# A change to a kernel

A Trainium2 kernel in raw Bass. Each change is traced through the code before it is run; then its result is given, and at the end why.

## The inputs

The reference program's inputs, by name, type and shape:

~~~text
L0_attn_hidden_states: float32 [4, 256, 256]
L0_attn_w_qkv: float32 [768, 256]
L0_attn_q_norm_w: float32 [256]
L0_attn_k_norm_w: float32 [256]
L0_attn_w_o: float32 [256, 256]
L0_ffn_w_up_q: int32 [1024, 256]
L0_ffn_w_up_scale: float32 [1024, 4]
L0_ffn_b_up: float32 [1024]
L0_ffn_w_up_lora_a: float32 [256, 16]
L0_ffn_w_up_lora_b: float32 [16, 1024]
L0_ffn_w_down_q: int32 [256, 1024]
L0_ffn_w_down_scale: float32 [256, 16]
L0_ffn_b_down: float32 [256]
L0_ffn_w_down_lora_a: float32 [1024, 16]
L0_ffn_w_down_lora_b: float32 [16, 256]
L1_attn_W_xproj: float32 [160, 256]
L1_attn_b_xproj: float32 [160]
L1_attn_W_dt: float32 [256, 128]
L1_attn_b_dt: float32 [256]
L1_attn_A_log: float32 [256, 16]
L1_ffn_ln1_w: float32 [256]
L1_ffn_ln2_w: float32 [256]
L1_ffn_Wq: float32 [256, 4096]
L1_ffn_Wk: float32 [256, 512]
L1_ffn_Wv: float32 [256, 512]
L1_ffn_Wo: float32 [4096, 256]
L1_ffn_Wr: float32 [256, 32]
L1_ffn_expert_bias: float32 [32]
L1_ffn_Wg: float32 [32, 256, 128]
L1_ffn_Wu: float32 [32, 256, 128]
L1_ffn_Wd: float32 [32, 128, 256]
L1_ffn_Wsg: float32 [256, 128]
L1_ffn_Wsu: float32 [256, 128]
L1_ffn_Wsd: float32 [128, 256]
~~~

## The kernel

This version passes the check below. Parts that the changes do not touch are left out, as marked.

~~~python
from contextlib import ExitStack
import numpy as np
import concourse.bass as bass
from concourse import mybir
F32 = mybir.dt.float32
F32R = mybir.dt.float32r
BF16 = mybir.dt.bfloat16
I32 = mybir.dt.int32
ALU = mybir.AluOpType
ACT = mybir.ActivationFunctionType
AX = mybir.AxisListType
ds = bass.ds
P = 128
B, S, D = 4, 256, 256
T = B * S
NT = T // P
KD = D // P
HALF = T // 2
TH = NT // 2
# ... lines 20 to 24 left out
DR, NS = 128, 16
NH1, KVH1, HD1 = 32, 4, 128
REP1 = NH1 // KVH1
NE, TOPK, FI = 32, 8, 128
class Count:
    def __init__(self, eng, sem):
        self.eng, self.sem, self.n = eng, sem, 0
    def add(self, ins):
        ins.then_inc(self.sem, 1)
        self.n += 1
    def settle(self):
        self.eng.wait_ge(self.sem, self.n)
# ... lines 37 to 43 left out
class Norm:
    def __init__(self, core, tag, sb, eps, weight=None, twice=None, rms=False, plain=None, z=None):
        self.c, self.eps, self.weight, self.twice, self.rms, self.plain, self.z = core, eps, weight, twice, rms, plain, z
        sem = core.sem
        self.own = sem(f"{tag}_stats_written")
# ... lines 49 to 61 left out
    def vector(self, dve, x, arrived=None, meanwhile=None):
        own = self.count = Count(dve, self.own)
        halves = [slice(h * TH, (h + 1) * TH) for h in range(2)]
        for h, ts in enumerate(halves):
# ... lines 66 to 69 left out
            for t in range(h * TH, (h + 1) * TH):
                dve.wait_ge(self.own, own.n - TH + 1)
# ... lines 72 to 82 left out
        scale = self.rs
        if self.twice is not None:
# ... lines 85 to 91 left out
            scale = self.rs2
# ... lines 93 to 112 left out
    def low(self, dve):
        for n, (half, k) in enumerate((h, k) for h in range(2) for k in range(KD)):
# ... lines 115 to 119 left out
            elif self.weight is not None:
                dve.scalar_tensor_tensor(self.c.xt_l[:, k, cols], bank, self.weight[:, k:k + 1],
                                         f(self.c.xt_h[:, k, cols]), ALU.mult, ALU.subtract).then_inc(self.lo_ready, 1)
# ... lines 123 to 125 left out
    def gpsimd(self, pool):
        for n in range(2 if self.twice is None else 4):
            ts = slice(n % 2 * TH, (n % 2 + 1) * TH)
            to, src = ((self.rs, self.ve), (self.rs2, self.ve2))[n // 2]
            pool.wait_ge(self.var_ready, n + 1)
            pool.tensor_tensor(to[:, ts], src[:, ts], self.c.neg_half[:, 0:TH], ALU.pow).then_inc(self.rstd_ready, 1)
    def tensor(self, pe, y=None):
        for half in range(2):
# ... lines 134 to 139 left out
    def scalar(self, act):
        for n, (half, k) in enumerate((h, k) for h in range(2) for k in range(KD)):
            act.wait_ge(self.turned, half + 1)
            cols = slice(half * HALF, half * HALF + HALF)
            scale = 1.0 if self.weight is None else self.weight[:, k:k + 1]
            act.activation(self.c.xt_h[:, k, cols], self.c.psum[:, 2 * half + k, :], ACT.Copy,
                           scale=scale).then_inc(self.hi_ready, 1)
    def ready(self, eng, half):
        eng.wait_ge(self.lo_ready, KD * (half + 1))
# ... lines 149 to 151 left out
        self.sem = lambda name: ctx.enter_context(nc.semaphore(name))
        sb = lambda name, shape, dt: ctx.enter_context(nc.sbuf_tensor(name, shape, dt))
        self.psum = ctx.enter_context(nc.psum_tensor("psum", [P, 8, 512], F32))
# ... lines 155 to 157 left out
        self.ident = sb("ident", [P, P], F32)
# ... lines 159 to 163 left out
        sb = lambda name, shape, dt: ctx.enter_context(self.nc.sbuf_tensor(name, shape, dt))
# ... lines 165 to 167 left out
def windowed_attention(core, x_in, w_qkv_t, q_norm_w, k_norm_w, w_o_t, consts, ffn):
    nc, sem, psum = core.nc, core.sem, core.psum
    QK = 2 * D
    BANDS = 3 * P
    FH = P // HD0
    scope, sb = core.stage()
    with scope:
# ... lines 175 to 206 left out
        pool_own = sem("a_pool_written")
# ... lines 208 to 234 left out
        QKB, VB, TURNB = (4, 5), (6, 7), (0, 1, 2, 3)
# ... lines 236 to 272 left out
        with nc.Block() as block:
            @block.sync
            def _(sp):
                for t in range(NT):
                    sp.dma_start(core.x[:, t, :], x_in[t * P:(t + 1) * P, :]).then_inc(loaded_x[t // TH], 16)
                sp.dma_start(core.ident[:], consts["ident"]).then_inc(loaded_c, 16)
# ... lines 279 to 289 left out
            def _(act):
# ... lines 291 to 293 left out
                act.activation(w_h[:], w_raw[:], ACT.Copy).then_inc(w_hi, 1)
                act.activation(wo_h[:], wo_raw[:], ACT.Copy).then_inc(w_hi, 1)
                act.wait_ge(zeroed, 1)
                norm.scalar(act)
                for t in range(NT):
# ... lines 299 to 305 left out
                    act.activation(qk[:, t, :], psum[:, QKB[t % 2], :], ACT.Copy).then_inc(qk_out, 1)
                    for par in range(2):
                        to, src = (a.rearrange("p (h c r) -> p h c r", c=2, r=HD0)[:, :, par, :]
                                   for a in (v[:, par, t, :], psum[:, VB[t % 2], 0:D]))
                        act.activation(to, src, ACT.Copy).then_inc(v_out, 1)
                for t in range(NT):
                    act.wait_ge(qk_turned, t + 1)
                    act.activation(qk_t[:, :, :, t * P:(t + 1) * P],
                                   psum[:, TURNB[t % 4], :].rearrange("p (a k n) -> p a k n", a=2, k=KD),
                                   ACT.Copy).then_inc(qkt_out, 1)
# ... lines 316 to 322 left out
                def turn(b, j):
                    act.wait_ge(p_turned, NH0 * b + (j + 1))
                    act.activation(pt[:, j % 2, :], psum[:, PTURN[j % 2], 0:BANDS], ACT.Copy).then_inc(p_out, 1)
                def finish(b, ft):
                    act.wait_ge(pv_done, 2 * b + (ft + 3))
                    act.activation(core.xt_h[:, ft, ds(b * S, S)], psum[:, PV[ft], 0:S], ACT.Copy).then_inc(o_hi, 1)
                run(act, dict(softmax=softmax, turn=turn, finish=finish))
            @block.gpsimd
            def _(pool):
                pool.memset(core.neg_half[:], -0.5).then_inc(pool_own, 1)
# ... lines 333 to 335 left out
                pool.wait_ge(pool_own, 1)
# ... lines 337 to 339 left out
                def stage_qk(b, n):
                    ft, n = n // 4, n % 4
                    at = ft * FH + n * 2
                    if n == 0:
                        pool.wait_ge(scored, 8 * b + (4 * ft + 4))
                        pool.tensor_copy(ks[:, ft, :], qk_t[:, 1, ft, ds(b * S, S)]).then_inc(qk_staged, 1)
                    rows = head_rows[:, n * 2:n * 2 + 2].rearrange("p (h n) -> p h n", n=1)
                    pool.tensor_tensor(qs[:, at:at + 2, :], qk_t[:, 0, ft:ft + 1, ds(b * S, S)].to_broadcast([P, 2, S]),
                                       rows.to_broadcast([P, 2, S]), ALU.mult).then_inc(qk_staged, 1)
# ... lines 349 to 353 left out
                for half in range(2):
                    cols = slice(half * NT, (half + 1) * NT)
                    pool.wait_ge(msq_ready, half + 1)
# ... lines 357 to 370 left out
            def _(dve):
# ... lines 372 to 374 left out
                for t in range(2):
                    for n in range(2):
                        scale = HD0 ** -0.5 if n == 0 else 1.0
# ... lines 378 to 385 left out
                def rope(t):
                    if t % TH == 0:
                        dve.wait_ge(rqk_ready, t // TH + 1)
                    if t >= 2:
                        dve.wait_ge(roped, t - 1)
                    for n in range(2):
                        src = qk[:, t, n * D:(n + 1) * D]
                        scale = rqk[:, 2 * t + n:2 * t + n + 1]
# ... lines 394 to 401 left out
                for t in range(NT + TH):
                    if t < NT:
                        if t % TH == TH - 1:
                            half = t // TH
                            cols = slice(half * NT, (half + 1) * NT)
                            dve.wait_ge(qk_out, 3 * (half + 1) * TH)
# ... lines 408 to 426 left out
                def finish(b, ft):
                    dve.wait_ge(o_hi, 2 * b + (ft + 1))
                    at = (slice(None), ft, ds(b * S, S))
                    dve.tensor_tensor(core.xt_l[at], psum[:, PV[ft], 0:S], f(core.xt_h[at]), ALU.subtract).then_inc(o_lo, 1)
# ... lines 431 to 436 left out
            def _(pe):
# ... lines 438 to 443 left out
                for t in range(NT):
                    norm.ready(pe, t // TH)
# ... lines 446 to 448 left out
                    cols = slice(t * P, (t + 1) * P)
# ... lines 450 to 456 left out
                for t in range(NT):
# ... lines 458 to 460 left out
                    for n in range(4):
                        ins = pe.transpose(psum[:, TURNB[t % 4], n * P:(n + 1) * P], qk[:, t, n * P:(n + 1) * P],
                                           core.ident[:])
# ... lines 464 to 466 left out
                def scores(b, n):
# ... lines 468 to 472 left out
                    for j in (2 * n, 2 * n + 1):
                        head = head_of(j)
                        for i in range(2):
                            bank = psum[:, SCORE + j % 4, i * S:i * S + (i + 1) * P]
                            pe.matmul(bank, qs[:, head, i * P:(i + 1) * P], ks[:, ft, 0:(i + 1) * P], start=True,
                                      stop=False, skip_group_check=True)
                            ins = pe.matmul(bank, core.ident_bf[:], mask[:, i * P:(2 * i + 1) * P], start=False,
                                            stop=True, skip_group_check=True)
                    ins.then_inc(scored, 1)
                def turn(b, j):
                    pe.wait_ge(p_normed, NH0 * b + (j + 1))
                    for i in range(3):
                        ins = pe.transpose(psum[:, PTURN[j % 2], i * P:(i + 1) * P], prob[:, j % 4, i * P:(i + 1) * P],
                                           core.ident[:])
                    ins.then_inc(p_turned, 1)
                def values(b, j):
# ... lines 489 to 493 left out
                    rows = slice(32 * p, 32 * p + 32)
                    cols = slice(ft * P + 32 * p, ft * P + 32 * p + 32)
                    bank = psum[rows, PV[ft], :]
                    pe.matmul(bank[:, 0:S], vs[:, par, 0, cols], pt[:, j % 2, 0:S], start=par == 0, stop=False,
                              skip_group_check=True)
                    ins = pe.matmul(bank[:, P:S], vs[:, par, 1, cols], pt[:, j % 2, S:], start=False, stop=par == 1,
                                    skip_group_check=True)
                    if j % FH == FH - 1:
                        ins.then_inc(pv_done, 1)
                run(pe, dict(scores=scores, turn=turn, values=values))
                pe.wait_ge(w_ready, 2)
                for t in range(NT):
# ... lines 506 to 508 left out
                    for k in range(KD):
                        ins = product(pe, psum[:, t % 4, 0:D], core.xt(k, slice(t * P, (t + 1) * P)),
                                      (wo_h[:, k, :], wo_l[:, k, :]), k == 0, k == KD - 1)
                    ins.then_inc(proj_done, 1)
class FfnWeights:
    BLOCK = 64
    def __init__(self, core, up_q_t, up_scale_t, down_q_t, down_scale_t):
# ... lines 516 to 520 left out
        self.scaled = core.sem("ffn_weights_scaled")
    def load(self, sp):
        for (q_t, scale_t), q, s in zip(self.given, (self.up_q, self.down_q), (self.up_s, self.down_s)):
            sp.dma_start(q.bitcast(I32), q_t.rearrange("(k p) n -> p k n", p=P)).then_inc(self.loaded, 16)
            blocks = P // self.BLOCK
            for n in range(scale_t.shape[0]):
                k, h = n // blocks, n % blocks
                sp.dma_start(s[h * self.BLOCK:(h + 1) * self.BLOCK, k, :],
                             scale_t[n:n + 1, :].to_broadcast([self.BLOCK, s.shape[2]])).then_inc(self.loaded, 16)
    def dequantize(self, pool):
        pool.wait_ge(self.loaded, 16 * sum(1 + scale_t.shape[0] for _, scale_t in self.given))
        for n, (q, s) in enumerate(((self.up_q, self.up_s), (self.down_q, self.down_s))):
            pool.tensor_scalar(q, q.bitcast(I32), -7.5, None, ALU.add).then_inc(self.less, 1)
            pool.wait_ge(self.less, n + 1)
            pool.tensor_tensor(s, q, s, ALU.mult).then_inc(self.scaled, 1)
def quantized_ffn(core, ffn, b_up, up_lora_a_t, up_lora_b, b_down, down_lora_a_t, down_lora_b):
    nc, sem, psum = core.nc, core.sem, core.psum
    UPC = FF // 512
    scope, sb = core.stage()
    with scope:
# ... lines 541 to 550 left out
        act_f = sb("act_f", [P, 4, HALF], F32)
        act_h, act_l = (sb(f"act_{n}", [P, KF, HALF], F32R) for n in "hl")
# ... lines 553 to 564 left out
        UPB, DOWNB = (4, 5, 6, 7), (0, 1, 2, 3)
        with nc.Block() as block:
            @block.sync
            def _(sp):
                for to, given in ((lora_ua, up_lora_a_t), (lora_ub, up_lora_b), (lora_da, down_lora_a_t),
                                  (lora_db, down_lora_b)):
                    sp.dma_start(to[:], given).then_inc(loaded_l, 16)
            @block.scalar
            def _(act):
                for to, given in ((bias_down, b_down.rearrange("(a n) -> a n", a=1).to_broadcast([P, D])),
                                  (bias_up, b_up.rearrange("(k p) -> p k", p=P))):
                    with nc.allow_non_contiguous_dma(reason="a bias of 1024 numbers"):
                        act.dma_start(to[:], given).then_inc(loaded_b, 16)
                act.wait_ge(weights, 1)
                act.activation(up_h[:], up_s, ACT.Copy).then_inc(w_hi, 1)
                norm.scalar(act)
                act.wait_ge(weights, 2)
                act.activation(down_h[:], down_s, ACT.Copy).then_inc(w_hi, 1)
# ... lines 583 to 602 left out
            def _(dve):
                def add_lora(n):
                    raw = (up_s.rearrange("p k (c n) -> p (k c) n", c=UPC), down_s.rearrange("p (g k) n -> p g (k n)", g=4))[n]
                    dve.wait_ge(ffn.scaled, n + 1)
# ... lines 607 to 619 left out
                for c in range(2):
# ... lines 621 to 624 left out
                    for t in range(c * TH, (c + 1) * TH):
                        finish(t)
            @block.tensor
            def _(pe):
# ... lines 629 to 642 left out
                for c in range(2):
                    norm.ready(pe, c)
                    for m in range(KF):
# ... lines 646 to 648 left out
                        for k in range(KD):
                            cols = slice(m * P, (m + 1) * P)
                            ins = product(pe, psum[:, UPB[n % 4], :], (up_h[:, k, cols], up_l[:, k, cols]),
                                          core.xt(k, slice(c * HALF, (c + 1) * HALF)), k == 0, k == KD - 1)
# ... lines 653 to 656 left out
                    for t in range(c * TH, (c + 1) * TH):
                        if t >= 4:
                            pe.wait_ge(x_added, t - 3)
                        cols = slice((t % TH) * P, (t % TH + 1) * P)
                        for m in range(KF):
                            if t % TH == 0:
                                pe.wait_ge(a_lo, c * KF + m + 1)
                            ins = product(pe, psum[:, DOWNB[t % 4], 0:D], (act_h[:, m, cols], act_l[:, m, cols]),
                                          (down_h[:, m, :], down_l[:, m, :]), m == 0, m == KF - 1)
                        ins.then_inc(down_done, 1)
# ... lines 667 to 673 stand in the diff
        norm = Norm(core, "ln2", sb, 1e-5, plain=norm_f)
        wx_raw = sb("wx_raw", [P, KD, DR + 2 * NS], F32)
        wx_h, wx_l = (sb(f"wx_{n}", [P, KD, DR], F32R) for n in "hl")
        wdt_raw = sb("wdt_raw", [P, D], F32)
        wdt_h, wdt_l = (sb(f"wdt_{n}", [P, D], F32R) for n in "hl")
        bias_r = sb("bias_r", [P, 1], F32)
        bias_b = sb("bias_b", [NS, 1], F32)
        bias_c = sb("bias_c", [P, NS], F32)
        bias_dt = sb("bias_dt", [P, KD], F32)
        a_raw = sb("a_raw", [P, KD, NS], F32)
        a_neg = sb("a_neg", [P, KD, NS], F32)
        dtr_f = sb("dtr_f", [P, T], F32)
        dtr_h, dtr_l = (sb(f"dtr_{n}", [P, T], F32R) for n in "hl")
        b_f = sb("b_f", [NS, T], F32)
        c_cols = sb("c_cols", [P, NT, NS], F32)
        dt = sb("dt", [P, KD, T], F32)
# ... lines 690 to 700 stand in the diff
        r_done = sem("c_dt_rank_projected")
        b_done = sem("c_b_projected")
        c_done = sem("c_c_projected")
        r_out = sem("c_dt_rank_out")
        r_hi = sem("c_dt_rank_high")
# ... lines 706 to 711 left out
        dt_done = sem("c_dt_projected")
        soft = sem("c_softplus_steps")
        dt_ready = sem("c_dt_ready")
        a_ready = sem("c_a_ready")
        decay_ready = sem("c_decay_ready")
# ... lines 717 to 726 stand in the diff
                with nc.allow_non_contiguous_dma(reason="biases"):
                    for to, given in (
                            (wx_raw[:], w_xproj_t.rearrange("(k p) n -> p k n", p=P)),
                            (wdt_raw[:], w_dt_t),
                            (bias_r[:], b_xproj[0:DR].rearrange("(p a) -> p a", a=1)),
                            (bias_b[:], b_xproj[DR:DR + NS].rearrange("(p a) -> p a", a=1)),
                            (bias_c[:], b_xproj[DR + NS:].rearrange("(a n) -> a n", a=1).to_broadcast([P, NS])),
                            (bias_dt[:], b_dt.rearrange("(k p) -> p k", p=P)),
                            (a_raw[:], a_log.rearrange("(k p) n -> p k n", p=P))):
                        sp.dma_start(to, given).then_inc(loaded, 16)
# ... lines 737 to 739 left out
                for n in range(NS):
                    if n >= BBUF:
                        sp.wait_ge(driven, KD * (n - BBUF + 1))
                    sp.dma_start(b_all[:, n % BBUF, :], b_rows[n:n + 1, :].to_broadcast([P, T]))\
                        .then_inc(b_loaded[n % BBUF], 16)
                attention.load(sp, 0)
            @block.gpsimd
# ... lines 747 to 753 stand in the diff
                own.settle()
                own.add(pool.tensor_tensor(wx_l[:], wx_raw[:, :, 0:DR], f(wx_h[:]), ALU.subtract))
                pool.tensor_tensor(wdt_l[:], wdt_raw[:], f(wdt_h[:]), ALU.subtract).then_inc(w_ready, 1)
                for half in range(2):
                    for k in range(KD):
                        cols = slice(half * HALF, (half + 1) * HALF)
                        pool.wait_ge(norm.lo_ready, 2 * half + k + 1)
                        pool.tensor_tensor(core.xt_l[:, k, cols], norm_f[:, k, cols], f(core.xt_h[:, k, cols]),
                                           ALU.subtract).then_inc(split, 1)
                for c in range(2):
                    pool.wait_ge(r_hi, c + 1)
                    cols = slice(c * HALF, (c + 1) * HALF)
                    pool.tensor_tensor(dtr_l[:, cols], dtr_f[:, cols], f(dtr_h[:, cols]), ALU.subtract).then_inc(r_lo, 1)
                for at in range(STEPS):
                    n, k = at // KD, at % KD
# ... lines 769 to 775 stand in the diff
            def _(act):
                norm.scalar(act)
                act.wait_ge(loaded, 16 * 7)
                for c in range(2):
                    act.wait_ge(b_done, c + 1)
                    act.activation(b_f[:, c * HALF:(c + 1) * HALF], psum[0:NS, BB[c], :], ACT.Identity,
                                   bias=bias_b[:]).then_inc(b_out, 1)
                for c in range(2):
                    act.wait_ge(r_done, c + 1)
                    act.activation(dtr_f[:, c * HALF:(c + 1) * HALF], psum[:, RB[c], :], ACT.Identity,
# ... lines 786 to 791 left out
                for k in range(KD):
                    act.wait_ge(soft, k + 1)
                    act.activation(t1[:, k, :], t1[:, k, :], ACT.Exp, scale=-1.0).then_inc(soft, 1)
                act.activation(a_neg[:], a_raw[:], ACT.Exp).then_inc(a_ready, 1)
                for k in range(KD):
# ... lines 797 to 829 stand in the diff
                own = norm.count
                dve.wait_ge(c_done, 1)
                dve.tensor_tensor(c_cols[:], psum[:, CB, 0:NT * NS].rearrange("p (t n) -> p t n", t=NT),
                                  bias_c[:].rearrange("p (t n) -> p t n", t=1).to_broadcast([P, NT, NS]), ALU.add)\
                    .then_inc(c_ready, 1)
                for c in range(2):
                    cols = slice(c * HALF, (c + 1) * HALF)
# ... lines 837 to 839 left out
                dve.tensor_scalar(a_neg[:], a_neg[:], -1.0, None, ALU.mult).then_inc(a_ready, 1)
                dve.wait_ge(soft, 2 * KD)
                for k in range(KD):
                    own.add(dve.tensor_scalar(dt[:, k, :], t1[:, k, :], 1.0, 1.0, ALU.add, ALU.subtract))
                own.settle()
                own.add(dve.tensor_tensor(u[:], t1[:], dt[:], ALU.subtract))
                own.settle()
                for k in range(KD):
# ... lines 848 to 853 stand in the diff
                    dve.wait_ge(soft, 2 * KD + k + 1)
# ... lines 855 to 870 stand in the diff
                                                  ALU.add))
                own.settle()
            @block.tensor
            def _(pe):
                norm.tensor(pe)
                pe.wait_ge(loaded, 16 * 7)
                for c in range(2):
                    pe.wait_ge(norm.lo_ready, KD * (c + 1))
                    for k in range(KD):
                        ins = pe.matmul(psum[0:NS, BB[c], :], wx_raw[:, k, DR:DR + NS],
                                        norm_f[:, k, c * HALF:(c + 1) * HALF], start=k == 0, stop=k == KD - 1)
                    ins.then_inc(b_done, 1)
                for t in range(NT):
                    for k in range(KD):
                        ins = pe.matmul(psum[:, CB, t * NS:(t + 1) * NS], norm_f[:, k, t * P:(t + 1) * P],
                                        wx_raw[:, k, DR + NS:], start=k == 0, stop=k == KD - 1, skip_group_check=True)
                ins.then_inc(c_done, 1)
                pe.wait_ge(w_ready, 1)
                for c in range(2):
                    pe.wait_ge(split, KD * (c + 1))
                    cols = slice(c * HALF, (c + 1) * HALF)
# ... lines 892 to 895 left out
                pe.wait_ge(r_lo, 2)
                pe.wait_ge(c_ready, 1)
                for k in range(KD):
                    for c in range(2):
                        cols = slice(c * HALF, (c + 1) * HALF)
# ... lines 901 to 927 stand in the diff
        part = lambda n, k: core.early[:, n, :].rearrange("p (k n) -> p k n", k=k)
        self.wq, self.wo, self.wkv = part(0, KD), part(1, REP1), core.early[:, 2, 0:2 * KD * HD1]\
            .rearrange("p (k n) -> p k n", k=KD)
        self.loaded = core.sem("attention_weights_loaded")
    def load(self, sp, g):
        wq, wk, wv, wo = self.given
        for to, src in ((self.wkv[:, :, 0:HD1], wk.rearrange("(k p) n -> p k n", p=P)[:, :, ds(g * HD1, HD1)]),
# ... lines 935 to 937 left out
            sp.dma_start(to, src).then_inc(self.loaded, 16)
def causal_attention(core, z, ln1_w, weights_in, consts):
    nc, sem, psum = core.nc, core.sem, core.psum
    STEPS, BANDS, QB = B * REP1, 3 * P, 4
    QC = QB * HD1
    scope, sb = core.stage()
    with scope:
# ... lines 945 to 959 left out
        k_h, k_l = (sb(f"k1_{n}", [P, 2, S], F32R) for n in "hl")
# ... lines 961 to 966 left out
        pt_h, pt_l = (sb(f"pt1_{n}", [P, 2, S], F32R) for n in "hl")
        pt_1 = sb("pt1_1", [P, 2, P], F32)
        ot_h, ot_l = (sb(f"ot1_{n}", [P, 2, S], F32R) for n in "hl")
# ... lines 970 to 996 left out
        PROJB, TURNB, SCOREB, PTURNB, PVB, WOB = (0, 1), 2, (3, 4), 5, 6, 7
# ... lines 998 to 1007 left out
        def ahead(g, m):
            return (g, m) if m < 2 * B else (g + 1, m - 2 * B)
        def ahead_b(g, b):
            return (g, b) if b < B else (g + 1, b - B)
        PIECE = 512
        PIECES = KD * 2 + 1 + REP1 // 2
        def weight_piece(n):
            if n < 2 * KD:
                return wq_h, wq_l, wq_raw, n // 2, 1, slice(n % 2 * PIECE, (n % 2 + 1) * PIECE)
            if n == 2 * KD:
                return wkv_h, wkv_l, wkv_raw, 0, KD, slice(0, 2 * HD1)
            return wo_h, wo_l, wo_raw, 2 * (n - 2 * KD - 1), 2, slice(0, D)
        def schedule(g, first, end, last):
            for n in range(first, end):
                at = lambda k: (g + (n + k) // STEPS, (n + k) % STEPS)
                own = not last or n < STEPS
                (gg, s), more = at(0), own and (not last or n // REP1 + 1 < B)
                b, r = s // REP1, s % REP1
                if own and (not last or n + 1 < STEPS):
# ... lines 1027 to 1029 left out
                if own and (not last or n + 1 < STEPS):
                    yield "peak", *at(1)
                if n >= 1 and (not last or n < STEPS + 1):
# ... lines 1033 to 1039 left out
                if n >= 2 and (not last or n < STEPS + 2):
# ... lines 1041 to 1053 left out
        def run(eng, does):
# ... lines 1055 to 1059 left out
            with eng.Fori(0, KVH1 - 1) as g:
                all_of(schedule(g, 3, STEPS + 3, False))
            all_of(schedule(KVH1 - 1, 3, STEPS + 3, True))
        with nc.Block() as block:
# ... lines 1064 to 1075 left out
            def _(act):
                def weights(g, piece):
# ... lines 1078 to 1080 left out
                    act.activation(hi[:, ds((g & 1) * raw.shape[1] + row, rows), cols], raw[:, row:row + rows, cols],
                                   ACT.Copy).then_inc(w_hi, 1)
# ... lines 1083 to 1086 left out
                def turn_q(g, m, c):
                    act.wait_ge(qk_turned, turn_index(g, m, c) + 1)
                    bank = psum[:, TURNB, :].rearrange("p (h t n) -> p h t n", h=2, t=2)
                    act.activation(q_0[:, m % 2, 2 * c:2 * c + 2, :], bank[:, :, 0, :], ACT.Copy).then_inc(first_out, 1)
                    act.activation(q_h[:, m % 2, 2 * c:2 * c + 2, :], bank[:, :, 1, :], ACT.Copy).then_inc(qk_hi, 1)
                def turn_k(g, b):
                    act.wait_ge(qk_turned, k_turn_index(g, b) + 1)
                    act.activation(k_0[:, b % 2, :], psum[:, TURNB, 0:P], ACT.Copy).then_inc(first_out, 1)
                    act.activation(k_h[:, b % 2, :], psum[:, TURNB, 0:S], ACT.Copy).then_inc(qk_hi, 1)
                def kv(g, b):
                    act.wait_ge(projected, kv_index(g, b) + 1)
                    bank = psum[:, PROJB[0], :].rearrange("p (t n) -> p t n", t=2)
                    act.activation(v_1[:, b % 2, :], bank[:, 1, HD1:], ACT.Copy).then_inc(first_out, 1)
                    act.activation(v_h[:, b % 2, :], bank[:, 0, HD1:], ACT.Copy).then_inc(v_hi, 1)
                def softmax(g, s):
                    act.wait_ge(max_ready, STEPS * g + (s + 1))
                    for i, cols in enumerate((slice(0, P), slice(P, BANDS))):
                        act.activation(prob[:, s % 2, cols], psum[:, SCOREB[s % 2], cols], ACT.Exp,
                                       bias=neg_max[:, s % 2, i:i + 1],
                                       accum_out=sums[:, s % 2, i:i + 1]).then_inc(exp_done, 1)
                def turn_probs(g, s):
                    act.wait_ge(p_turned, STEPS * g + (s + 1))
                    act.activation(pt_1[:, s % 2, :], psum[:, PTURNB, S:BANDS], ACT.Copy).then_inc(first_out, 1)
                    act.activation(pt_h[:, s % 2, :], psum[:, PTURNB, 0:S], ACT.Copy).then_inc(p_hi, 1)
                def values(g, s):
                    act.wait_ge(pv_done, STEPS * g + (s + 1))
                    act.activation(ot_h[:, s % 2, :], psum[:, PVB, 0:S], ACT.Copy).then_inc(o_hi, 1)
# ... lines 1114 to 1116 left out
            def _(pool):
                def weights(g, piece):
                    hi, lo, raw, row, rows, cols = weight_piece(piece)
                    where = ds((g & 1) * raw.shape[1] + row, rows)
                    src = raw[:, row:row + rows, cols]
                    pool.wait_ge(w_hi, PIECES * g + (piece + 1))
                    ins = pool.tensor_tensor(lo[:, where, cols], src, f(hi[:, where, cols]), ALU.subtract)
# ... lines 1124 to 1137 left out
                def kv(g, b):
# ... lines 1139 to 1141 left out
                    cols = slice(0, 2 * HD1)
                    pool.tensor_tensor(kr[:].rearrange("p t n -> p (t n)"), part_a[:, slot, cols], part_b[:, slot, cols],
                                       ALU.add).then_inc(roped, 1)
                def softmax(g, s):
                    pool.wait_ge(rden_ready, STEPS * g + (s + 1))
                    for i, cols in enumerate((slice(0, P), slice(P, BANDS))):
                        at = prob[:, s % 2, cols]
                        ins = pool.tensor_tensor(at, at, rden[:, s % 2, i:i + 1].to_broadcast([P, (i + 1) * P]), ALU.mult)
# ... lines 1150 to 1152 left out
            def _(dve):
                norm.vector(dve, core.x)
                dve.wait_ge(loaded_c, 16 * 4)
                dve.tensor_scalar(tables[:, 0], tables[:, 1], HD1 ** -0.5, None, ALU.mult).then_inc(tables_own, 1)
                dve.wait_ge(tables_own, 1)
                def rope(slot, src, kind, t, heads):
                    cos, sin = ((tables[:, kind, n, t:t + 1, :] if t is not None else tables[:, kind, n, :, :])
                                .to_broadcast([P, heads, HD1]) for n in range(2))
# ... lines 1161 to 1173 left out
                def kv(g, b):
                    index = kv_index(g, b)
                    dve.wait_ge(v_hi, B * g + (b + 1))
# ... lines 1177 to 1191 left out
                def peak(g, s):
                    dve.wait_ge(scored, STEPS * g + (s + 1))
# ... lines 1194 to 1196 left out
                    dve.wait_ge(masked, STEPS * g + (s + 1))
# ... lines 1198 to 1201 left out
                def turn_probs(g, s):
                    dve.wait_ge(p_hi, STEPS * g + (s + 1))
                    dve.tensor_tensor(pt_l[:, s % 2, :], psum[:, PTURNB, 0:S], f(pt_h[:, s % 2, :]),
                                      ALU.subtract).then_inc(p_lo, 1)
                def softmax(g, s):
                    dve.wait_ge(exp_done, 2 * STEPS * g + (2 * s + 2 + 4))
                    dve.reciprocal(rden[:, s % 2, :], sums[:, s % 2, :]).then_inc(rden_ready, 1)
                def values(g, s):
                    dve.wait_ge(o_hi, STEPS * g + (s + 1))
                    dve.tensor_tensor(ot_l[:, s % 2, :], psum[:, PVB, 0:S], f(ot_h[:, s % 2, :]),
                                      ALU.subtract).then_inc(o_lo, 1)
                def project_out(g, s):
# ... lines 1214 to 1216 left out
                    dve.wait_ge(wo_done, B * g + (b + 1))
                    dve.wait_ge(z_added, B * g + (b + 1))
# ... lines 1219 to 1224 left out
            def _(pe):
# ... lines 1226 to 1229 left out
                pe.sem_inc(z_added, B)
# ... lines 1231 to 1280 left out
                def scores(g, s):
# ... lines 1282 to 1284 left out
                    pe.wait_ge(exp_done, 2 * STEPS * g + (2 * s + 2))
                    bank = psum[:, SCOREB[s % 2], :]
                    first, second = bank[:, 0:P], bank[:, P:BANDS]
                    pe.matmul(first, q_0[:, m % 2, h % QB, :], k_0[:, b % 2, :], start=True, stop=True,
                              skip_group_check=True)
# ... lines 1290 to 1292 left out
                def turn_probs(g, s):
                    pe.wait_ge(p_normed, STEPS * g + (s + 1))
                    pe.wait_ge(p_lo, STEPS * g + (s + 1))
# ... lines 1296 to 1299 left out
                def values(g, s):
                    b = s // REP1
                    pe.wait_ge(p_lo, STEPS * g + (s + 2))
                    pe.wait_ge(o_lo, STEPS * g + (s + 1))
                    product(pe, psum[:, PVB, 0:S], (v_h[:, b % 2, :], v_l[:, b % 2, :]),
                            (pt_h[:, s % 2, :], pt_l[:, s % 2, :]), True, False, True)
                    pe.matmul(psum[:, PVB, P:S], v_1[:, b % 2, :], pt_1[:, s % 2, :], start=False, stop=True,
                              skip_group_check=True).then_inc(pv_done, 1)
                def project_out(g, s):
                    b, h = s // REP1, s % REP1
                    pe.wait_ge(o_lo, STEPS * g + (s + 2))
                    if s == 0:
                        pe.wait_ge(w_ready, 2 * g + 2)
                    if h == 0:
                        pe.wait_ge(z_added, B * g + (b + B))
# ... lines 1315 to 1323 left out
def experts(core, z, ln2_w, w_router, bias, w_gate, w_up, w_down, shared_gate, shared_up, shared_down, out):
    nc, sem, psum = core.nc, core.sem, core.psum
    scope, sb = core.stage()
    SHARED = NE
    with scope:
# ... lines 1329 to 1363 left out
        GATEB, UPB, DOWNB = 0, 2, 4
# ... lines 1365 to 1371 left out
        with nc.Block() as block:
            @block.sync
            def _(sp):
# ... lines 1375 to 1377 left out
                sp.dma_start(bias_sb[:], bias.rearrange("(a n) -> a n", a=1).to_broadcast([P, NE])).then_inc(loaded_c, 16)
                def load(e, j):
                    for n, w in enumerate((w_gate, w_up)):
                        src = shared_gate if n == 0 else shared_up
                        if not isinstance(e, int) or e < NE:
                            src = w.rearrange("e (k p) n -> p e k n", p=P)[:, ds(e, 1)]
                            sp.dma_start(raw[:, j, n:n + 1, :].rearrange("p a (k n) -> p a k n", k=KD), src)\
                                .then_inc(loaded[j], 16)
                        else:
                            sp.dma_start(raw[:, j, n, :].rearrange("p (k n) -> p k n", k=KD),
                                         src.rearrange("(k p) n -> p k n", p=P)).then_inc(loaded[j], 16)
                    src = w_down.rearrange("e p n -> p e n")[:, ds(e, 1)] if not isinstance(e, int) or e < NE else \
                        shared_down.rearrange("p (a n) -> p a n", a=1)
                    sp.dma_start(raw[:, j, 2:3, :], src).then_inc(loaded[j], 16)
# ... lines 1392 to 1404 left out
            def _(act):
# ... lines 1406 to 1410 left out
                def split_gu(e, j):
# ... lines 1412 to 1414 left out
                    act.activation(gu_h[:, j], raw[:, j, 0:2, :].rearrange("p a (k n) -> p a k n", k=KD),
                                   ACT.Copy).then_inc(gu_hi, 1)
                def split_down(e, j):
                    if not isinstance(e, int) or e >= 2:
                        act.wait_ge(down_done, NT * e - NT)
                    act.activation(wd_h[:, j], raw[:, j, 2, :], ACT.Copy).then_inc(wd_hi, 1)
                split_gu(0, 0)
                def step(e, j):
# ... lines 1423 to 1425 left out
                    for c in range(2):
# ... lines 1427 to 1432 left out
                        act.activation(hid_h[:, j, cols], hid[:, c, :], ACT.Copy).then_inc(hid_hi, 1)
                run(act, step)
            @block.gpsimd
            def _(pool):
# ... lines 1437 to 1441 left out
                def split_gu(e, j):
                    src = raw[:, j, 0:2, :].rearrange("p a (k n) -> p a k n", k=KD)
                    pool.wait_ge(gu_hi, e + 1)
                    pool.tensor_tensor(gu_l[:, j], src, f(gu_h[:, j]), ALU.subtract).then_inc(gu_ready, 1)
# ... lines 1446 to 1460 left out
            def _(dve):
# ... lines 1462 to 1488 left out
                def add(e, t):
                    dve.wait_ge(down_done, NT * e + ((t | 1) + 1))
                    dve.wait_ge(added, NT * e + (t + 1))
                    src = psum[:, DOWNB + t // 2, (t % 2) * D:(t % 2 + 1) * D]
                    scale = weight[:, ds(e, 1), t] if not isinstance(e, int) else weight[:, e, t:t + 1]
                    dve.scalar_tensor_tensor(core.x[:, t, :], src, scale, core.x[:, t, :], ALU.mult, ALU.add)\
                        .then_inc(added, 1)
# ... lines 1496 to 1556 left out
        core = Core(nc, ctx)
# ... lines 1558 to 1584 left out
    for part in range(3):
# ... lines 1586 to 1616 left out
~~~

## The check

Each version is built for the chip and then run in the instruction-level simulator with its race detector on. The run must end, and the outputs must be finite and agree with the reference within bounds. A version can fail by a data race, a semaphore race, a deadlock, NaN or inf, wrong values, a read of memory that it has not written, or a refusal by the build. The simulator fills memory that was never written with NaN and refuses most reads of bytes that still belong to an earlier tile. The race detector takes semaphore waits and drains, with what follows from them, as order. Queue order serves between TensorE's matmuls and transposes, except in the row-tile case below; on another engine it does not order a compute instruction's write after an earlier compute instruction's read, whatever the distance. It also counts as data races, when nothing orders them, two engines on one PSUM bank and 32-partition quadrant, reads included; two matmuls from different row tiles of one tiling mode into one bank and quadrant; and two Pool instructions in which different Q7 cores both read or both write the same 16 partitions, the cores being counted from each operand's start partition. A wait on an engine's compute instruction covers its earlier compute instructions. Most reads of SBUF or PSUM bytes last written under another tensor's name are refused, padding included.

## Change 1, to the kernel above

~~~diff
--- before.py
+++ after.py
@@ -667,7 +667,9 @@
 def selective_scan(core, w_xproj_t, b_xproj, w_dt_t, b_dt, a_log, b_rows, attention):
     nc, sem, psum = core.nc, core.sem, core.psum
     STEPS = KD * NS
+    PARTS = 2 * STEPS
     BBUF = 4
+    ON_ACT = TH - 1
     scope, sb = core.stage()
     with scope:
         norm_f = sb("xn_f", [P, KD, T], F32)
@@ -690,11 +692,10 @@
         t1 = sb("t1", [P, KD, T], F32)
         t2 = sb("t2", [P, KD, T], F32)
         u = sb("u", [P, KD, T], F32)
-        decay = sb("decay", [P, KD, B, S], F32)
         b_all = sb("b_all", [P, BBUF, T], F32)
         drive = sb("drive", [P, KD, T], F32)
         h = sb("h", [P, KD, T], F32)
-        scaled = sb("scaled", [P, KD, NT, P], F32)
+        scaled = sb("scaled", [P, 4, TH, P], F32)
         loaded = sem("c_loaded")
         pool_own = sem("c_pool_written")
         w_ready = sem("c_weights_ready")
@@ -717,10 +718,13 @@
         driven = sem("c_drive_ready")
         scanned = sem("c_scanned")
         h_turned = sem("c_state_turned")
-        c_scaled = sem("c_state_scaled")
+        c_scaled = sem("c_state_scaled_by_act")
+        c_scaled_v = sem("c_state_scaled_by_vector")
         summed = sem("c_summed")
         RB, BB, CB, DTB = (4, 5), (6, 7), 3, (0, 1, 2, 3)
-        TURNB, YB = (0, 2), (4, 6)
+        DECAYB, TURNB, YB = 0, 2, (4, 6)
+        def part(i):
+            return i // 4, i // 2 % KD, i % 2
         with nc.Block() as block:
             @block.sync
             def _(sp):
@@ -747,7 +751,6 @@
             def _(pool):
                 norm.gpsimd(pool)
                 own = Count(pool, pool_own)
-                own.add(pool.memset(decay[:], 0.0))
                 pool.wait_ge(loaded, 16 * 7)
                 own.add(pool.tensor_copy(wx_h[:], wx_raw[:, :, 0:DR]))
                 own.add(pool.tensor_copy(wdt_h[:], wdt_raw[:]))
@@ -769,7 +772,7 @@
                     if n == 0:
                         pool.wait_ge(dt_ready, k + 1)
                     else:
-                        pool.wait_ge(scanned, at - KD + 1)
+                        pool.wait_ge(scanned, 2 * (at - KD + 1))
                     pool.wait_ge(b_loaded[n % BBUF], 16 * (n // BBUF + 1))
                     pool.tensor_tensor(drive[:, k, :], u[:, k, :], b_all[:, n % BBUF, :], ALU.mult).then_inc(driven, 1)
             @block.scalar
@@ -797,33 +800,32 @@
                     act.wait_ge(soft, KD + k + 1)
                     act.activation(t2[:, k, :], t1[:, k, :], ACT.Ln, bias=1.0).then_inc(soft, 1)
                 act.wait_ge(a_ready, 2)
-                act.wait_ge(pool_own, 1)
                 act.wait_ge(c_ready, 1)
-                def decays(at):
-                    n, k = at // KD, at % KD
-                    if n == 0:
+                def decays(i):
+                    n, k, half = part(i)
+                    if i < 2 * KD:
                         act.wait_ge(dt_ready, k + 1)
-                    else:
-                        act.wait_ge(scanned, at - KD + 1)
-                    src = dt[:, k, :].rearrange("p (b s) -> p b s", b=B)
-                    act.activation(decay[:, k, :, 1:S], src[:, :, 1:S], ACT.Exp,
+                    if i >= 2:
+                        act.wait_ge(scanned, i - 1)
+                    src = dt[:, k, half * HALF:(half + 1) * HALF].rearrange("p (b s) -> p b s", b=B // 2)
+                    to = psum[:, DECAYB + i % 2, :].rearrange("p (b s) -> p b s", b=B // 2)
+                    act.activation(to[:, :, 1:S], src[:, :, 1:S], ACT.Exp,
                                    scale=a_neg[:, k, n:n + 1]).then_inc(decay_ready, 1)
-                def weigh(at):
-                    n, k = at // KD, at % KD
-                    act.wait_ge(h_turned, at + 1)
-                    if n >= 1:
-                        act.wait_ge(summed, at - KD + 1)
-                    for t in range(NT):
-                        src = psum[:, TURNB[k] + t // TH, (t % TH) * P:(t % TH + 1) * P]
-                        ins = act.activation(scaled[:, k, t, :], src, ACT.Copy, scale=c_cols[:, t, n:n + 1])
+                def weigh(i):
+                    n, k, half = part(i)
+                    act.wait_ge(h_turned, i + 1)
+                    if i >= 4:
+                        act.wait_ge(summed, i - 3)
+                    for t in range(ON_ACT):
+                        ins = act.activation(scaled[:, i % 4, t, :], psum[:, TURNB + i % 2, t * P:(t + 1) * P], ACT.Copy,
+                                             scale=c_cols[:, half * TH + t, n:n + 1])
                     ins.then_inc(c_scaled, 1)
                 decays(0)
-                for at in range(STEPS):
-                    if at + 1 < STEPS:
-                        decays(at + 1)
-                    if at >= 1:
-                        weigh(at - 1)
-                weigh(STEPS - 1)
+                decays(1)
+                for i in range(PARTS):
+                    if i + 2 < PARTS:
+                        decays(i + 2)
+                    weigh(i)
             @block.vector
             def _(dve):
                 norm.vector(dve, core.x)
@@ -848,6 +850,9 @@
                     own.add(dve.tensor_scalar(dt[:, k, :].rearrange("p (c n) -> p c n", c=2), psum[:, 2 * k:2 * k + 2, :],
                                               bias_dt[:, k:k + 1], 0.0, ALU.add, ALU.max))
                 own.settle()
+                for n in range(2):
+                    edge = psum[:, DECAYB + n, :].rearrange("p (b s) -> p b s", b=B // 2)[:, :, 0:1]
+                    own.add(dve.memset(edge, 0.0))
                 own.add(dve.tensor_tensor(u[:], u[:], dt[:], ALU.add))
                 own.settle()
                 for k in range(KD):
@@ -855,16 +860,31 @@
                     own.add(dve.tensor_tensor(dt[:, k, :], t2[:, k, :], u[:, k, :], ALU.add))
                     own.settle()
                     dve.tensor_tensor(u[:, k, :], dt[:, k, :], norm_f[:, k, :], ALU.mult).then_inc(dt_ready, 1)
-                for at in range(STEPS):
-                    n, k = at // KD, at % KD
-                    dve.wait_ge(decay_ready, at + 1)
-                    dve.wait_ge(driven, at + 1)
-                    if n >= 1:
-                        dve.wait_ge(h_turned, at - KD + 1)
-                    dve.tensor_tensor_scan(h[:, k, :], decay[:, k, :, :].rearrange("p b s -> p (b s)"), drive[:, k, :],
+                def scan(i):
+                    n, k, half = part(i)
+                    cols = slice(half * HALF, (half + 1) * HALF)
+                    dve.wait_ge(decay_ready, i + 1)
+                    dve.wait_ge(driven, i // 2 + 1)
+                    if i >= 4:
+                        dve.wait_ge(h_turned, i - 3)
+                    dve.tensor_tensor_scan(h[:, k, cols], psum[:, DECAYB + i % 2, :], drive[:, k, cols],
                                            0.0, ALU.mult, ALU.add).then_inc(scanned, 1)
+                def weigh(i):
+                    n, k, half = part(i)
+                    dve.wait_ge(h_turned, i + 1)
+                    if i >= 4:
+                        dve.wait_ge(summed, i - 3)
+                    for t in range(ON_ACT, TH):
+                        ins = dve.tensor_scalar(scaled[:, i % 4, t, :], psum[:, TURNB + i % 2, t * P:(t + 1) * P],
+                                                c_cols[:, half * TH + t, n:n + 1], None, ALU.mult)
+                    ins.then_inc(c_scaled_v, 1)
+                for i in range(PARTS):
+                    scan(i)
+                    if i >= 1:
+                        weigh(i - 1)
+                weigh(PARTS - 1)
                 for k in range(KD):
-                    dve.wait_ge(summed, STEPS - KD + k + 1)
+                    dve.wait_ge(summed, PARTS - 2 * (KD - 1 - k))
                     for c in range(2):
                         x = core.x[:, c * TH:(c + 1) * TH, k * P:(k + 1) * P]
                         own.add(dve.tensor_tensor(x, psum[:, YB[k] + c, :].rearrange("p (t n) -> p t n", t=TH), x,
@@ -901,27 +921,27 @@
                         ins = product(pe, psum[:, DTB[2 * k + c], :], (wdt_h[:, k * P:(k + 1) * P], wdt_l[:, k * P:(k + 1) * P]),
                                       (dtr_h[:, cols], dtr_l[:, cols]))
                     ins.then_inc(dt_done, 1)
-                def turn(at):
-                    n, k = at // KD, at % KD
-                    pe.wait_ge(scanned, at + 1)
-                    if n >= 1:
-                        pe.wait_ge(c_scaled, at - KD + 1)
-                    for t in range(NT):
-                        ins = pe.transpose(psum[:, TURNB[k] + t // TH, (t % TH) * P:(t % TH + 1) * P],
-                                           h[:, k, t * P:(t + 1) * P], core.ident[:])
+                def turn(i):
+                    n, k, half = part(i)
+                    pe.wait_ge(scanned, i + 1)
+                    if i >= 2:
+                        pe.wait_ge(c_scaled, i - 1)
+                        pe.wait_ge(c_scaled_v, i - 1)
+                    for t in range(TH):
+                        ins = pe.transpose(psum[:, TURNB + i % 2, t * P:(t + 1) * P],
+                                           h[:, k, half * HALF + t * P:half * HALF + (t + 1) * P], core.ident[:])
                     ins.then_inc(h_turned, 1)
-                def add(at):
-                    n, k = at // KD, at % KD
-                    pe.wait_ge(c_scaled, at + 1)
-                    for c in range(2):
-                        ins = pe.matmul(psum[:, YB[k] + c, :], core.ident[:], scaled[:, k, c * TH:(c + 1) * TH, :],
-                                        start=n == 0, stop=n == NS - 1, skip_group_check=True)
-                    ins.then_inc(summed, 1)
-                for at in range(STEPS):
-                    turn(at)
-                    if at >= 1:
-                        add(at - 1)
-                add(STEPS - 1)
+                def add(i):
+                    n, k, half = part(i)
+                    pe.wait_ge(c_scaled, i + 1)
+                    pe.wait_ge(c_scaled_v, i + 1)
+                    pe.matmul(psum[:, YB[k] + half, :], core.ident[:], scaled[:, i % 4, :, :],
+                              start=n == 0, stop=n == NS - 1, skip_group_check=True).then_inc(summed, 1)
+                for i in range(PARTS):
+                    turn(i)
+                    if i >= 1:
+                        add(i - 1)
+                add(PARTS - 1)
 class AttentionWeights:
     def __init__(self, core, wq, wk, wv, wo):
         self.given = wq, wk, wv, wo
~~~

### Trace

1. Hunks in order.
- Adds `PARTS = 64`, `ON_ACT = TH - 1 = 3` (T = 1024, NT = 8, TH = 4, KD = 2, HALF = 512, NS = 16).
- Drops SBUF `decay`; `scaled` becomes `[P, 4, TH, P]`.
- Adds `c_scaled_v`; DECAYB = 0 (banks 0, 1), TURNB = 2 (banks 2, 3), YB = (4, 6); `part(i)` gives n, k, half.
- Pool: `memset(decay)` removed.
- Pool: wait on `scanned` doubled.
- ScalarE: `wait_ge(pool_own, 1)` removed; `decays` writes PSUM bank i % 2; `weigh` reads tiles 0 to 2 of bank 2 + i % 2; new loop order.
- VectorE: two memsets of PSUM edge columns.
- VectorE: `scan(i)` reads decay from PSUM; new `weigh(i)` reads tile 3 of bank 2 + i % 2; final `summed` wait changed.
- TensorE: `turn(i)`, `add(i)` per half, waiting on both scaled semaphores.

2. Space and shapes. `scaled` is 4·4·128·4 = 8 KiB per partition, as before (2·8·128·4); `decay` is gone, so SBUF shrinks. A bank viewed as `p (b s)` with b = 2 gives s = 256 = S, so `1:S` fits. `part(0..4)` = (0,0,0), (0,0,1), (0,1,0), (0,1,1), (1,0,0); `part(63)` = (15,1,1).

3. Operand legality. The memsets and the Exp activation write fp32 to PSUM, a 4-byte dtype. The scan takes one tensor input from PSUM (decay) and one from SBUF (`drive`); the Trainium skill, PSUM — Partial Sum Buffer, allows a VectorE instruction one PSUM tensor input. `tensor_scalar` reads PSUM with an SBUF pointer scalar. The add matmul has 4·128 = 512 output columns, one bank. Whether the builder puts further limits on a scan operand in PSUM, the Trainium skill does not say.

4. Removed Pool memset. `own` now counts only the two copies and the later subtract; `own.settle()` uses `self.n`, so it adjusts. ScalarE's `pool_own` wait guarded only the zeroing of `decay`. Its job passes to `dt_ready`, examined next.

5. Edge memsets on banks 0 and 1. Before them, `own.settle()` covers VectorE's `tensor_scalar` reads of banks 0 to 3. ScalarE's reads of the dt banks feed `t1`, and `dve.wait_ge(soft, 2 * KD)` precedes the memsets; the ScalarE lines 786 to 791 are left out. After the memsets come `own.settle()` and then the increment of `dt_ready`. `decays(0)` and `decays(1)` have i < 4 and wait `dt_ready >= 1`, so ScalarE's first writes of banks 0 and 1 follow the memsets. Columns 0 and 256 are never written by `to[:, :, 1:S]` and stay zero; the rest hold fresh decays.

6. Decay banks between ScalarE and VectorE. `decays(i)` for i ≥ 2 waits `scanned >= i - 1`, which means scan(i − 2), the last reader of bank i % 2, is complete. For i = 2: `scanned >= 1`, scan(0), bank 0. For i = 63: `scanned >= 62`, scan(61), bank 1. `scan(i)` waits `decay_ready >= i + 1`. The next scan on that bank, i + 2, waits for decays(i + 2). Both directions are closed.

7. `drive` and `h`. Pool step at = 2 (n = 1, k = 0) waits `scanned >= 2`: scans 0 and 1, both halves of k = 0. At = 31 waits 60: scans 58, 59 are at 29, k = 1. `scan(i)` waits `driven >= i // 2 + 1`. `scan(4)` overwrites `h[:, 0, 0:512]` after `h_turned >= 1`, turn(0), its reader. These counts agree.

8. Turn banks, TensorE against the readers. `turn(2)` writes bank 2 after `c_scaled >= 1` and `c_scaled_v >= 1`, both weigh(0). `turn(0)` follows `scanned >= 1`, which follows `dt_ready` and with it the earlier readers of banks 2 and 3. Each weigh(i) waits `h_turned >= i + 1`. The writer is ordered with each reader.

9. Turn banks, the two readers against each other. Is there an order between ScalarE's weigh(0) and VectorE's weigh(0)?
- ScalarE's stream: decays(0), decays(1), decays(2), weigh(0). Waits so far: `a_ready`, `c_ready`, `dt_ready >= 2`, `scanned >= 1`, `h_turned >= 1`. It reads `psum[:, 2, 0:384]` on all 128 partitions.
- VectorE's stream: scan(0), scan(1), weigh(0). Waits so far: `decay_ready >= 2`, `driven >= 1`, `h_turned >= 1`. It reads `psum[:, 2, 384:512]` on all 128 partitions.
- ScalarE after VectorE would need a wait on `c_scaled_v`, or on an event following VectorE's weigh(0), such as `scanned >= 3`. ScalarE has `scanned >= 1` only, and `h_turned >= 1` comes from turn(0), which waited on `scanned >= 1`.
- VectorE after ScalarE would need `c_scaled >= 1`, or `decay_ready >= 4` (decays(3) is issued after weigh(0)). VectorE holds `decay_ready >= 2`, which covers decays(1) and earlier.
Neither chain exists. The columns are disjoint, but the bank and all four quadrants are the same. The Trainium skill, PSUM — Partial Sum Buffer, states that a ScalarE read paired with a VectorE read on one bank and quadrant collides, disjoint columns included, and the check counts such a pair as a data race.

10. Later trips. For i = 30, ScalarE holds `scanned >= 31` from decays(32), covering scan(30); VectorE's weigh(30) comes after scan(31). VectorE holds `decay_ready >= 32`, covering decays(31), issued before ScalarE's weigh(29). `summed >= 27` covers weigh(26) only. Bank 2 is again read by both without order. For i = 63 both wait `h_turned >= 64` and `summed >= 60` and read bank 3 unordered. The conflict recurs on every trip.

11. `scaled` slots. Slot i % 4 is rewritten after `summed >= i - 3`, add(i − 4). ScalarE writes t = 0 to 2, VectorE t = 3; `add(i)` waits on both. VectorE's read of `c_cols` follows its own earlier write; `act.wait_ge(c_ready, 1)` precedes decays(0), whose `decay_ready` VectorE waits on, which supplies the order.

12. Sums. Banks YB[k] + half are 4, 5, 6, 7, one group each, `start` at n = 0. The final wait is 62 for k = 0 (adds up to 61 cover i = 60, 61, the last k = 0 parts) and 64 for k = 1. While VectorE reads banks 4 and 5, TensorE writes 6 and 7 only.

13. Progress. decays(2) needs scan(0), which needs decays(0). ScalarE's weigh(0) needs turn(0), which needs scan(0). scan(2) needs decays(2); turn(2) needs both weigh(0), and VectorE's follows scan(1), needing decays(1). scan(3) needs decays(3), after ScalarE's weigh(0). No cycle appears, and the pattern repeats by one shift per trip.

14. Weighing. Counts, slots, accumulation and progress hold. The one fault found is in step 9: ScalarE's `activation` and VectorE's `tensor_scalar` read PSUM bank 2 with no order between them, first at i = 0, and no schedule supplies a semaphore chain. A build refusal of the PSUM scan operand would come earlier, but no printed line points to one. The forecast is a data race, reported as a PSUM bank conflict.

Verdict before the run: it fails with a data race (chance of passing: 4 in 100).

### Result

The version failed with a data race.

~~~text
PsumBankConflict: PSUM bank conflict (core 0): Activation READ(psum) and the earlier DVE READ(psum) both use PSUM bank 2, partitions 0-31, and nothing orders them: the earlier instruction is DVE instruction #477 and engine Activation is only synchronized with DVE instructions through #475.
Prior Instruction I-3134 : DVE TensorScalarPtr wait:S[c_state_turned]>=1 out=[dt.float32@scaled_set+384:[[2048, 128], [1, 128]]] in=[dt.float32@psum_set+1408:[[4096, 128], [1, 128]], dt.float32@c_cols_set+48:[[128, 128], [1, 1]]] op0=AluOpType.mult reverse0=False op1=AluOpType.bypass reverse1=False apply_transpose=False is_tensor_scalar_addr=False is_scalar_tensor_tensor=False is_tensor_tensor_scan=False negate_second_output=False  update:S[c_state_scaled_by_vector]++1
Current Instruction I-2611 : ACT Activation wait:S[c_state_turned]>=1 out=[dt.float32@scaled_set:[[2048, 128], [1, 128]]] in=[dt.float32@psum_set+1024:[[4096, 128], [1, 128]], 0, dt.float32@c_cols_set:[[128, 128], [1, 1]], 0] func=ActivationFunctionType.Copy 
~~~

## Trying a fix

Step 9 found this: `psum_set+1408` is VectorE's tile 3 and `psum_set+1024` ScalarE's tile 0 of bank 2; #475 fits scan(0), #477 VectorE's weigh(0). Waiting for `c_scaled` in VectorE's `weigh` orders every trip without holding back ScalarE's decays.

~~~diff
--- before.py
+++ after.py
@@ -873,4 +873,5 @@
                     n, k, half = part(i)
                     dve.wait_ge(h_turned, i + 1)
+                    dve.wait_ge(c_scaled, i + 1)
                     if i >= 4:
                         dve.wait_ge(summed, i - 3)
~~~

VectorE's read of part i now follows all three ScalarE reads; `turn(i + 2)` waits for both before ScalarE reads that bank again. The new risk is a cycle, but ScalarE's `weigh(i)` needs only `scan(i)`, `turn(i)` and `add(i - 4)`, none behind VectorE's `weigh(i)`. Only ScalarE raises `c_scaled`, so its count is in order. A hidden fault after the first trip, or wrong values, remains possible but unlikely, since the counts hold through part 63. Chance of passing: 90 in 100.

The patched version passed the check.

The run confirms that one wait in VectorE's `weigh` is enough for this check; the patched version was not run on a chip. The patch cures the fault and keeps the split of tiles, but gives up the overlap of the two readers on one part; VectorE's `weigh(i)` may still overlap ScalarE's `weigh(i + 1)`, which reads the other bank. "without holding back ScalarE's decays" is too strong: the wait can also delay `scan(i + 2)`, for which `decays(i + 4)` waits. The `h_turned` wait beside it is now implied.

## Why change 1 failed

The deciding rule comes from the Trainium skill, PSUM — Partial Sum Buffer: two engines must not use one bank and quadrant at once, reads and disjoint columns included. On a chip, overlapping reads raise a collision error, and the readers mostly get wrong data. Before the change, ScalarE alone weighed the turned banks, so no second reader needed an order.

The trace in hindsight. Step 9 decided it. Step 10's "`summed >= 27` covers weigh(26) only" is right when read as weigh(26) at the latest: `add(26)` waits on both scaled semaphores at 27. The step does not name `h_turned >= 31`, which reaches weigh(28) by way of `turn(30)`; weigh(30) stays uncovered, so the finding stands.

Step 5 rested on left-out ScalarE lines for the earlier readers of banks 0 and 1. The doubt of steps 3 and 14 is settled: the version was built and ran, and the patched version passed with the PSUM operand of the scan in place.

To carry over. When a change splits the evacuation of one PSUM bank and quadrant between ScalarE and VectorE, check for a semaphore chain between the two readers, not only from the writer to each; reads of disjoint columns there can still collide.
